# A change to a kernel

A Trainium2 kernel in Tile for eight cores. Each change is traced through the code before it is run; then its result is given, and at the end why.

## The inputs

From the reference program:

~~~python
kernel_name = 'mk_conv_preact_d2_conv_nchw256_d268d0'
~~~

The reference program's inputs, by name, type and shape, before any split over the cores:

~~~text
x: bfloat16 [32, 256, 32, 32]
L0_conv_weight: bfloat16 [256, 256, 3, 3]
L0_conv_bias: bfloat16 [256]
L1_conv_w1: bfloat16 [64, 256]
L1_conv_bn_gamma: bfloat16 [64]
L1_conv_bn_beta: bfloat16 [64]
L1_conv_bn_mean: bfloat16 [64]
L1_conv_bn_var: bfloat16 [64]
L1_conv_w2: bfloat16 [784, 64]
L1_conv_b2: bfloat16 [784]
~~~

## The kernel

This version passes the check below.

~~~python
import numpy as np
import concourse.bass as bass
from concourse import mybir
from concourse import replica_groups as RG
from concourse.dve_ops import TENSOR_ADD_SAT
from concourse.libnrt import PhysicalAddress
BF = mybir.dt.bfloat16
F16 = mybir.dt.float16
F32 = mybir.dt.float32
AF = mybir.ActivationFunctionType
ALU = mybir.AluOpType
NI = 4
HW = 1024
RB, CB = 11, 4
NW = RB * CB
PS = 24
Q = 126
FMAX = 65504.0
def input_shard_spec():
    return {"x": (("core_a", "core_b", "hbm"), None, None, None)}
def weave(*streams):
    steps = [(p, n, g) for n, (g, ps) in enumerate(st for st in streams if st) for p in ps]
    for _, _, g in sorted(steps, key=lambda e: (e[0], e[1])):
        next(g, None)
def kernel(tc, ins, outs):
    nc = tc.nc
    out = outs[0]
    x = ins["x"]
    gmat = np.zeros((128, 128), np.float32)
    for c in range(128):
        gmat[c, (c // 8) * 8:(c // 8) * 8 + 8] = 1.0 / 8.0
    par = (np.arange(128) // 16) % 2
    const = np.concatenate([gmat, (par == 0)[:, None], (par == 1)[:, None], np.eye(128)], axis=1).astype(np.float32)
    const_d = nc.inline_tensor(const)
    with tc.tile_pool(name="land", bufs=1, space=bass.MemoryType.DRAM) as dpool, \
            tc.sbuf_pool(name="persist", bufs=1) as pp, \
            tc.sbuf_pool(name="work", bufs=2) as wk, \
            tc.psum_pool(name="ps_cv", bufs=2) as ps_cv, \
            tc.psum_pool(name="ps_gen", bufs=4) as ps_gen, \
            tc.psum_pool(name="ps_c", bufs=1) as ps_c:
        land = [dpool.tile([8, 256, HW], BF, name=f"land{i}") for i in range(NI)]
        xt = [pp.tile([128, 2, HW], BF, name=f"x{i}") for i in range(NI)]
        with tc.collective(replica_groups=[list(range(8))], shared_outs=[l[:] for l in land], sems=2 * NI + 2) as cc:
            def xload(i):
                nc.scalar.dma_start(out=xt[i][:], in_=x[i].rearrange("(h c) y w -> c h (y w)", h=2))
            cst = pp.tile([128, 258], F32, name="cst")
            wpool_cm = tc.sbuf_pool(name="wload", bufs=1)
            wpool = wpool_cm.__enter__()
            wraw = [wpool.tile([128, 2304], BF, name=f"wraw{i}") for i in range(2)]
            wq = [wpool.tile([128, 2304], F16, name=f"wq{i}") for i in range(2)]
            wv = ins["L0_conv_weight"]
            for h in range(2):
                nc.sync.dma_start(out=xt[0][:, h, :], in_=x[0, 128 * h:128 * h + 128].rearrange("c y w -> c (y w)"))
            nc.scalar.dma_start(out=cst[:], in_=const_d[:])
            for oh in range(2):
                nc.sync.dma_start(out=wraw[oh][:], in_=wv[oh * 128:(oh + 1) * 128].rearrange("o c i j -> o (c i j)"))
            w1raw = pp.tile([128, 256], BF, name="w1raw")
            w2raw = pp.tile([98, 8, 128], BF, name="w2raw")
            b2raw = pp.tile([16, 49], BF, name="b2raw")
            cbb = pp.tile([128, 2], BF, name="cbb")
            bnb = pp.tile([128, 4], BF, name="bnb")
            ae = [pp.tile([128, 2, 34, 2, 17], F16, name=f"ae{i}") for i in range(2)]
            V = [pp.tile([128, 2, 4, 34, 16], F16, name=f"V{i}") for i in range(2)]
            zpad = [pp.tile([128, 2, CB, 39, 14], BF, name=f"zpad{i}") for i in range(2)]
            yt = [pp.tile([128, CB, 33, 8], BF, name=f"yt{i}") for i in range(2)]
            wp = pp.tile([128, 16, 168], BF, name="wp")
            bp = pp.tile([16, 168], BF, name="bp")
            xw = [pp.tile([128, 3, 4, CB, 128], BF, name=f"xw{k}") for k in range(2)]
            with nc.allow_non_contiguous_dma(reason="small parameter loads"):
                nc.sync.dma_start(out=cbb[:], in_=ins["L0_conv_bias"].rearrange("(h c) -> c h", h=2))
                for d in range(2):
                    nc.sync.dma_start(out=w2raw[:, :, 64 * d:64 * d + 64],
                                      in_=ins["L1_conv_w2"].rearrange("(t r) o -> r t o", r=98))
                    nc.sync.dma_start(out=w1raw[64 * d:64 * d + 64, :], in_=ins["L1_conv_w1"][:, :])
                for d in range(2):
                    for n, nm in enumerate(("bn_gamma", "bn_beta", "bn_mean", "bn_var")):
                        nc.sync.dma_start(out=bnb[64 * d:64 * d + 64, n:n + 1],
                                          in_=ins["L1_conv_" + nm].rearrange("(c o) -> c o", o=1))
                nc.sync.dma_start(out=b2raw[:], in_=ins["L1_conv_b2"].rearrange("(g k) -> g k", g=16))
            for k in range(2):
                for r in (0, 33):
                    nc.gpsimd.memset(ae[k][:, :, r], 0.0)
                nc.gpsimd.memset(ae[k][:, :, 1:33, 1, 0:1], 0.0)
                nc.gpsimd.memset(ae[k][:, :, 1:33, 0, 0:1], 0.0)
                nc.gpsimd.memset(ae[k][:, :, 1:33, :, 16:17], 0.0)
            nc.gpsimd.memset(wp[:], 0.0)
            nc.gpsimd.memset(bp[:], 0.0)
            for k in range(2):
                for h in range(2):
                    nc.gpsimd.memset(zpad[k][:, h, :, 0:3], 0.0)
                    nc.gpsimd.memset(zpad[k][:, h, :, 35:39], 0.0)
                    nc.gpsimd.memset(zpad[k][:, h, 0, 3:35, 0:3], 0.0)
                    nc.gpsimd.memset(zpad[k][:, h, 3, 3:35, 11:14], 0.0)
                nc.gpsimd.memset(yt[k][:, :, 32, :], 0.0)
                nc.gpsimd.memset(xw[k][64:128, 1, 3], 0.0)
            gm = cst[:, 0:128]
            m0, m1 = cst[:, 128:129], cst[:, 129:130]
            idf = cst[:, 130:258]
            warmw = pp.tile([128, 512], BF, name="warmw")
            nc.vector.memset(warmw[:], 0.0)
            eps = pp.tile([128, 2], F32, name="eps")
            nc.vector.memset(eps[:, 0:1], 1e-5)
            nc.vector.memset(eps[:, 1:2], 0.25e-5)
            warm = pp.tile([128, 1], F32, name="warm")
            nc.scalar.activation(warm[:], eps[:, 0:1], AF.Sqrt)
            ident = pp.tile([128, 128], BF, name="ident")
            nc.vector.tensor_copy(ident[:], idf)
            idq = {}
            for v in (0.5, 0.25, -0.25):
                idq[v] = pp.tile([128, 128], F16, name=f"idq{len(idq)}")
                nc.vector.tensor_scalar(idq[v][:], idf, v, None, ALU.mult)
            cbias = pp.tile([128, 2], F32, name="cbias")
            def stats(src, tag, var_scale, eps_col, sc):
                st = wk.tile([128, 2, 2, 6], F32, name="st" + tag)
                mv = wk.tile([128, 2, 2], F32, name="mv" + tag)
                for h in range(2):
                    for k in range(2):
                        nc.vector.bn_stats(st[:, h, k, :], src[:, h, 512 * k:512 * k + 512])
                    yield
                for h in range(2):
                    nc.vector.bn_aggr(mv[:, h, :], st[:, h, :, :])
                sq = wk.tile([128, 2], F32, name="sq" + tag)
                nc.vector.tensor_tensor(sq[:], mv[:, :, 0], mv[:, :, 0], ALU.mult)
                nc.vector.tensor_tensor(mv[:, :, 1], mv[:, :, 1], sq[:], ALU.add)
                yield
                ps = ps_gen.tile([128, 512], F32, name="gen")
                nc.tensor.matmul(ps[:, 0:4], gm, mv[:].rearrange("p h s -> p (h s)"), start=True, stop=True)
                yield
                gv = wk.tile([128, 2, 2], F32, name="gv" + tag)
                nc.vector.tensor_copy(gv[:].rearrange("p h s -> p (h s)"), ps[:, 0:4])
                nc.vector.tensor_tensor(sq[:], gv[:, :, 0], gv[:, :, 0], ALU.mult)
                nc.vector.tensor_tensor(sq[:], gv[:, :, 1], sq[:], ALU.subtract)
                nc.vector.tensor_scalar(sq[:], sq[:], 0.0, None, ALU.max)
                nc.scalar.activation(sq[:], sq[:], AF.Sqrt, bias=eps[:, eps_col:eps_col + 1], scale=var_scale)
                yield
                nc.vector.reciprocal(sc[:, :, 0], sq[:])
                nc.vector.scalar_tensor_tensor(sc[:, :, 1], gv[:, :, 0], -1.0, sc[:, :, 0], ALU.mult, ALU.mult)
                yield
            U = [pp.tile([128, 24, 128], F16, name=f"U{oh}") for oh in range(2)]
            TAPS = (((0, 0.5),), ((0, 0.25), (1, 0.25), (2, 0.25)), ((0, 0.25), (1, -0.25), (2, 0.25)), ((2, 0.5),))
            combos = [(k, ch, i) for k in range(4) for ch in range(2) for i in range(3)]
            def clip_steps(oh):
                for q in range(2):
                    sl = slice(1152 * q, 1152 * q + 1152)
                    nc.vector.tensor_scalar(wq[oh][:, sl], wraw[oh][:, sl], FMAX, -FMAX, ALU.min, ALU.max)
            def prep_conv_w(oh):
                wvw = wq[oh][:].rearrange("o (c t) -> o c t", t=9)
                for n0 in range(0, 24, 4):
                    ps = ps_gen.tile([128, 4, 128], F32, name="gen")
                    for u in range(4):
                        k, ch, i = combos[n0 + u]
                        for m, (j, v) in enumerate(TAPS[k]):
                            nc.tensor.matmul(ps[:, u, :], wvw[:, ch * 128:ch * 128 + 128, 3 * i + j], idq[v][:],
                                             start=(m == 0), stop=(m == len(TAPS[k]) - 1))
                    if (n0 // 4) % 2:
                        nc.vector.tensor_copy(U[oh][:, n0:n0 + 4, :], ps[:])
                    else:
                        nc.scalar.copy(U[oh][:, n0:n0 + 4, :], ps[:])
                    yield
            w1T = pp.tile([128, 2, 128], BF, name="w1T")
            bnsc = pp.tile([128, 2], F32, name="bnsc")
            ab = pp.tile([Q, 16, PS], BF, name="ab")
            def prep_involution():
                ps = ps_gen.tile([128, 4, 256], BF, name="gen")
                for h in range(2):
                    nc.tensor.transpose(ps[:, 0, h * 128:h * 128 + 128], w1raw[:, h * 128:h * 128 + 128], ident[:])
                nc.vector.tensor_copy(w1T[:].rearrange("p h o -> p (h o)"), ps[:, 0, :])
                yield
                ps = ps_gen.tile([128, 1024], BF, name="gen")
                for t in range(8):
                    nc.tensor.transpose(ps[:, 98 * t:98 * t + 98], w2raw[:, t, :], ident[0:98, 0:98])
                nc.vector.tensor_copy(wp[:].rearrange("p g (a b) -> p g a b", b=14)[:, :, 2:9, 7:14],
                                      ps[:, 0:784].rearrange("p (g i j) -> p g i j", g=16, i=7))
                nc.vector.tensor_copy(bp[:].rearrange("p (a b) -> p a b", b=14)[:, 2:9, 7:14],
                                      b2raw[:].rearrange("g (i j) -> g i j", i=7))
                yield
                ps = ps_gen.tile([128, 512], F32, name="gen")
                for r in range(3):
                    for s in range(8):
                        off = 14 * (2 - r) + 7 - s
                        nc.tensor.matmul(ps[0:Q, (r * 8 + s) * 16:(r * 8 + s) * 16 + 16],
                                         bp[:, off:off + Q], ident[0:16, 0:16], start=True, stop=True)
                nc.vector.tensor_copy(ab[:].rearrange("p g s -> p s g"), ps[0:Q, 0:384].rearrange("p (s g) -> p s g", g=16))
                bnf = pp.tile([128, 4], F32, name="bnf")
                nc.vector.tensor_copy(bnf[:], bnb[:])
                sd = pp.tile([128, 2], F32, name="sd")
                nc.scalar.activation(sd[:, 0:1], bnf[:, 3:4], AF.Sqrt, bias=eps[:, 0:1])
                nc.vector.reciprocal(sd[:, 1:2], sd[:, 0:1])
                nc.vector.tensor_tensor(bnsc[:, 0:1], bnf[:, 0:1], sd[:, 1:2], ALU.mult)
                nc.vector.tensor_tensor(sd[:, 0:1], bnf[:, 2:3], bnsc[:, 0:1], ALU.mult)
                nc.vector.tensor_tensor(bnsc[:, 1:2], bnf[:, 1:2], sd[:, 0:1], ALU.subtract)
                yield
            xbs = {}
            def pre_steps(i):
                X = xt[i]
                e = ae[i % 2]
                sc = wk.tile([128, 2, 2], F32, name="sca")
                yield from stats(X, "a", 0.25, 1, sc)
                for h in range(2):
                    xr = X[:, h, :].rearrange("p (y w e) -> p y w e", y=32, e=2)
                    for par_ in range(2):
                        o = e[:, h, 1:33, 1 - par_, par_:par_ + 16]
                        nc.scalar.activation(o, xr[:, :, :, par_], AF.Identity, bias=sc[:, h, 1:2], scale=sc[:, h, 0:1])
                yield
                E0, E1 = e[:, :, :, 0, 0:16], e[:, :, :, 0, 1:17]
                O0, O1 = e[:, :, :, 1, 0:16], e[:, :, :, 1, 1:17]
                for k, (a, b, op) in enumerate(((E0, E1, ALU.subtract), (O0, E1, ALU.add), (E1, O0, ALU.subtract), (O1, O0, ALU.subtract))):
                    eng = nc.vector if k < (3 if i == 0 else 2) else nc.gpsimd
                    eng.tensor_tensor(V[i % 2][:, :, k], a, b, op)
                yield
                xb = wk.tile([128, 2, HW], F32, name="xb")
                xbs[i] = xb
                for h in range(2):
                    nc.scalar.activation(xb[:, h, :], X[:, h, :], AF.Identity, bias=cbias[:, h:h + 1])
                yield
            def w16(a):
                return a.rearrange("p (a b) -> p a b", a=16)
            def conv_steps(i, oh):
                X = xt[i]
                v = V[i % 2]
                def finish(rh, bank, c1, t):
                    u = wk.tile([128, 256], F32, name="u")
                    q = wk.tile([128, 16, 16, 2], F16, name="q")
                    nc.vector.custom_op(TENSOR_ADD_SAT, out=q[:, :, :, 0], in0=w16(t[:]), in1=w16(bank[1][:, 0, :]), s0=FMAX, s1=-FMAX)
                    nc.vector.tensor_tensor(u[:], c1[:], bank[1][:, 0, :], ALU.subtract)
                    nc.vector.custom_op(TENSOR_ADD_SAT, out=q[:, :, :, 1], in0=w16(u[:]), in1=w16(bank[1][:, 1, :]), s0=FMAX, s1=-FMAX)
                    sl = slice(512 * rh, 512 * rh + 512)
                    nc.gpsimd.tensor_tensor(X[:, oh, sl], q[:].rearrange("p a b c -> p (a b c)"), xbs[i][:, oh, sl], ALU.add)
                todo = None
                for rh in range(2):
                    bank = [ps_cv.tile([128, 2, 256], F32, name="cv") for _ in range(2)]
                    for b in range(2):
                        for k in (2 * b, 2 * b + 1):
                            for n in range(6):
                                ch, ti = divmod(n, 3)
                                nc.tensor.matmul(bank[b][:, k % 2, :], U[oh][:, 6 * k + n, :],
                                                 v[:, ch, k, 16 * rh + ti:16 * rh + ti + 16, :],
                                                 start=(n == 0), stop=(n == 5))
                        if b == 0:
                            if todo:
                                finish(*todo)
                        else:
                            c1 = wk.tile([128, 256], F32, name="c1")
                            t = wk.tile([128, 256], F32, name="t")
                            nc.scalar.copy(c1[:], bank[0][:, 1, :])
                            nc.vector.tensor_tensor(t[:], bank[0][:, 0, :], c1[:], ALU.add)
                            todo = (rh, bank, c1, t)
                        yield
                finish(*todo)
                yield
            def mid_steps(i):
                X = xt[i]
                zp = zpad[i % 2]
                y = yt[i % 2]
                sc = wk.tile([128, 2, 2], F32, name="scb")
                yield from stats(X, "b", 1.0, 0, sc)
                for hh in range(2):
                    xr = X[:, hh, :].rearrange("p (y w) -> p y w", y=32)
                    for cb in range(CB):
                        lo, hi = max(0, 8 * cb - 3), min(32, 8 * cb + 11)
                        o = zp[:, hh, cb, 3:35, lo - 8 * cb + 3:hi - 8 * cb + 3]
                        eng = nc.gpsimd if (hh == 1 and i > 0) else nc.vector
                        eng.tensor_scalar(o, xr[:, :, lo:hi], sc[:, hh, 0:1], sc[:, hh, 1:2], ALU.mult, ALU.add)
                yield
                for rh in range(2):
                    ps = ps_gen.tile([128, 512], F32, name="gen")
                    for hh in range(2):
                        nc.tensor.matmul(ps[:], w1T[:, hh, :], zp[:, hh, :, 3 + 16 * rh:19 + 16 * rh, 3:11],
                                         start=(hh == 0), stop=(hh == 1))
                    nc.scalar.activation(y[:, :, 16 * rh:16 * rh + 16, :], ps[:].rearrange("p (c y w) -> p c y w", c=CB, y=16),
                                         AF.Relu, bias=bnsc[:, 1:2], scale=bnsc[:, 0:1])
                    yield
            def win_steps(i, h, xwt):
                zp = zpad[i % 2]
                for bp2 in range(2):
                    px = ps_gen.tile([128, 2, CB, 128], BF, name="gen")
                    for u in range(2):
                        blk = 2 * bp2 + u
                        for cb in range(CB):
                            nc.tensor.transpose(px[0:Q, u, cb, :], zp[:, h, cb, 9 * blk:9 * blk + 9, :].rearrange("p a b -> p (a b)"), ident[:])
                    yield
                    nc.vector.tensor_copy(xwt[0:Q, 0, 2 * bp2:2 * bp2 + 2], px[0:Q])
                    if bp2 == 0:
                        yield
                nc.sync.dma_start(out=xwt[0:84, 1, 0:4], in_=xwt[42:126, 0, 0:4])
                nc.sync.dma_start(out=xwt[84:126, 1, 0:3], in_=xwt[0:42, 0, 1:4])
                nc.sync.dma_start(out=xwt[0:42, 2, 0:3], in_=xwt[84:126, 0, 0:3])
                nc.sync.dma_start(out=xwt[42:126, 2, 0:3], in_=xwt[0:84, 0, 1:4])
                yield
            def gen_steps(i, h, A, split):
                y = yt[i % 2]
                yv = y[:].rearrange("o cb (rb r) s -> o r s rb cb", r=3)
                Af = A[:].rearrange("q g s w -> q (g s) w")
                chunks = [(k, min(11, 192 - k)) for k in range(0, 192, 11)]
                for c0 in range(0, len(chunks), 4):
                    quad = chunks[c0:c0 + 4]
                    tiles = [ps_gen.tile([128, 11, NW], F32, name="gen") for _ in quad]
                    for p0 in range(0, len(quad), 2):
                        for j in range(11):
                            for u in range(2):
                                k0, n = quad[p0 + u]
                                if j >= n:
                                    continue
                                g, s = divmod(k0 + j, PS)
                                r, s = divmod(s, 8)
                                lo = 64 * u
                                off = 14 * (2 - r) + 7 - s
                                nc.tensor.matmul(tiles[p0 + u][:, j, :], wp[lo:lo + 64, 8 * h + g, off:off + 128],
                                                 yv[lo:lo + 64, r, s, :, :], start=True, stop=True)
                    for u, (k0, n) in enumerate(quad):
                        if split and u in (1, 3) and c0 in (0, 8, 12):
                            nc.vector.tensor_copy(Af[:, k0:k0 + n, :], tiles[u][0:Q, 0:n, :])
                        else:
                            nc.scalar.copy(Af[:, k0:k0 + n, :], tiles[u][0:Q, 0:n, :])
                    yield
            def con_steps(i, h, A, xwt):
                X = xt[i]
                for r0 in range(0, RB, 4):
                    rbs = range(r0, min(r0 + 4, RB))
                    pc = ps_c.tile([128, 2, 2, 8, 32], F32, name="pc")
                    for rb in rbs:
                        b, rr = divmod(rb - r0, 2)
                        for cb in range(CB):
                            w = rb * CB + cb
                            ops = [(pc[32 * t:32 * t + 32, b, :, 3 * rr:3 * rr + 3, 8 * cb:8 * cb + 8],
                                    xwt[0:Q, rb % 3, rb // 3, cb, 32 * t:32 * t + 32]) for t in range(4)]
                            for t, (o, l) in enumerate(ops):
                                nc.tensor.matmul(o, l, ab[:, 8 * h + 2 * t:8 * h + 2 * t + 2, :], start=True, stop=False,
                                                 tile_position=(0, 32 * t))
                            for t, (o, l) in enumerate(ops):
                                nc.tensor.matmul(o, l, A[:, 2 * t:2 * t + 2, :, w], start=False, stop=True,
                                                 tile_position=(0, 32 * t))
                    yield
                    tt = wk.tile([128, 2, 192], F32, name="tt")
                    pv = [pc[:, :, g2, 0:6, :].rearrange("p b r c -> p b (r c)") for g2 in range(2)]
                    if r0 + 4 <= RB:
                        pieces = [(slice(0, 2), 192, 96 * r0)]
                    else:
                        pieces = [(slice(0, 1), 192, 96 * r0), (slice(1, 2), 64, 96 * r0 + 192)]
                    for bs, n, px0 in pieces:
                        nb = bs.stop - bs.start
                        xs = X[:, h, px0:px0 + nb * n].rearrange("p (b n) -> p b n", b=nb)
                        nc.vector.scalar_tensor_tensor(tt[:, bs, 0:n], pv[0][:, bs, 0:n], m0, xs, ALU.mult, ALU.add)
                        nc.vector.scalar_tensor_tensor(xs, pv[1][:, bs, 0:n], m1, tt[:, bs, 0:n], ALU.mult, ALU.add)
                    yield
            ov = out.rearrange("(r i) c y w -> i r c (y w)", i=NI)
            def exchange(sends, collects):
                def cut(t, piece):
                    _, c0, cn, p0, pn, _ = piece
                    return t[c0:c0 + cn, p0:p0 + pn]
                def mine(piece):
                    i, c0, cn, p0, pn, _ = piece
                    if cn == 256:
                        return xt[i][:, :, p0:p0 + pn]
                    return xt[i][:, c0 // 128, p0:p0 + pn]
                def split(t, piece):
                    return t.rearrange("(h p) x -> p h x", h=2) if piece[2] == 256 else t
                for arm in tc.SwitchCoreId([mybir.EngineType.Pool], n=128):
                    r = arm.logical % 8
                    base = arm.logical - r
                    phys = [RG.logical_to_physical_core_id(base + c, 0) for c in range(8)]
                    pa = PhysicalAddress.from_phys(phys[0], node_id=0)
                    if r != 0:
                        mask = RG.get_dma_mask_from_physical(arm.pa.phys, phys[0])
                        for pc in sends:
                            cc.remote_dma(split(cut(land[pc[0]][r], pc), pc), mine(pc), remote_sem=cc.sems[pc[5]],
                                          pid=pa.pnc, routing_id=pa.rid, dma_engine_mask=mask)
                    else:
                        cc.wait_entry_barrier(synchronizes=[l[:] for l in land])
                        tot = sum(bin(RG.get_dma_mask_from_physical(phys[c], phys[0])).count("1") for c in range(1, 8))
                        for pc in sends:
                            nc.gpsimd.dma_start(split(cut(ov[pc[0], 0], pc), pc), mine(pc))
                        for pc in collects:
                            i, c0, cn, p0, pn, sm = pc
                            cc.wait_inc(cc.sems[sm], tot, acquire=[land[i][:, c0:c0 + cn, p0:p0 + pn]])
                            nc.gpsimd.dma_start(ov[i, 1:8, c0:c0 + cn, p0:p0 + pn], land[i][1:8, c0:c0 + cn, p0:p0 + pn])
            pieces = [(n // 2, 128 * (n % 2), 128, 0, HW, n) for n in range(2 * NI - 1)]
            last = [(NI - 1, 128, 128, 384 * k, min(384, HW - 384 * k), 2 * NI - 1 + k) for k in range(3)]
            def move(n):
                exchange([pieces[n]], [pieces[n - 1]] if n else [])
                yield
            apool_box = []
            def drain(g):
                for _ in g:
                    pass
            def warm_pe(n):
                ps = ps_gen.tile([128, 512], F32, name="gen")
                for _ in range(n):
                    nc.tensor.matmul(ps[:], warmw[:, 0:128], warmw[:], start=True, stop=True)
            def body():
                warm_pe(9)
                pre0 = pre_steps(0)
                next(pre0)
                next(pre0)
                clip_steps(0)
                next(pre0)
                next(pre0)
                next(pre0)
                next(pre0)
                next(pre0)
                weave((prep_conv_w(0), (1, 2, 3, 4, 5, 6)), (pre0, (3.5,)))
                xload(1)
                clip_steps(1)
                nc.vector.tensor_copy(cbias[:], cbb[:])
                next(pre0)
                pre1 = pre_steps(1)
                weave((conv_steps(0, 0), (0, 2, 4, 6, 8)), (prep_conv_w(1), (1, 1.5, 3, 3.5, 5, 5.5)),
                      (pre1, (4.2, 5.2, 6.1, 6.2, 7.8, 7.9)))
                xload(2)
                wpool_cm.__exit__(None, None, None)
                apool_box.append(tc.sbuf_pool(name="abuf", bufs=3, reuse_waits="tile"))
                apool = apool_box[0].__enter__()
                weave((conv_steps(0, 1), (0, 2, 4, 6, 8)), (pre1, (1.2, 3.2, 5.2)), (prep_involution(), (2.4, 4.4, 6.4)))
                xload(3)
                weave((conv_steps(1, 0), (0, 2, 4, 6, 8)), (mid_steps(0), (1.1, 1.2, 2.1, 2.2, 4.2, 4.3, 4.9, 8.2, 8.3)))
                prev = None
                for s in range(2 * NI):
                    i, h = divmod(s, 2)
                    A = apool.tile([Q, 8, PS, NW], BF, name="A")
                    unit = s + 3
                    cv = conv_steps(*divmod(unit, 2)) if unit < 2 * NI else None
                    pre = pre_steps(unit // 2 + 1) if (unit % 2 == 1 and unit // 2 + 1 < NI) else None
                    mid = mid_steps(i + 1) if (h == 1 and i + 1 < NI) else None
                    weave((gen_steps(i, h, A, s >= 5), (0, 2, 4, 6, 8)),
                          cv and (cv, (0.5, 2.5, 4.5, 6.5, 8.5)),
                          prev and (con_steps(*prev), (0.8, 1.5, 2.8, 3.5, 4.8, 5.5)),
                          (win_steps(i, h, xw[h]), (0.7, 1.6, 2.6, 3.2)),
                          pre and (pre, (0.2, 1.2, 1.4, 2.55, 3.3, 3.9, 4.2, 5.2, 7)),
                          mid and (mid, (0.2, 1.2, 1.4, 2.55, 3.3, 3.9, 4.2, 7.1, 7.2)),
                          s and (move(s - 1), (6,)))
                    prev = (i, h, A, xw[h])
                con = con_steps(*prev)
                for k in range(3):
                    next(con)
                    next(con)
                    exchange([last[k]], [last[k - 1]] if k else pieces[-1:])
                exchange([], [last[-1]])
            with tc.manual_schedule():
                body()
            apool_box[0].__exit__(None, None, None)
~~~

## The check

Each version is built for the chip and then run in the instruction-level simulator with its race detector on. The run must end, and the outputs must be finite and agree with the reference within bounds. A version can fail by a data race, a semaphore race, a deadlock, NaN or inf, wrong values, a read of memory that it has not written, or a refusal by the build. The simulator fills memory that was never written with NaN and refuses most reads of bytes that still belong to an earlier tile. Tile gives a tile its slot at its first write; tiles of one tag take their slots in the order in which the code first writes them, while other ready work may be reordered; a deadlock over slots is found when the kernel is built. The race detector takes semaphore waits and drains, with what follows from them, as order. Queue order serves between TensorE's matmuls and transposes, except in the row-tile case below; on another engine it does not order a compute instruction's write after an earlier compute instruction's read, whatever the distance. It also counts as data races, when nothing orders them, two engines on one PSUM bank and 32-partition quadrant, reads included; two matmuls from different row tiles of one tiling mode into one bank and quadrant; and two Pool instructions in which different Q7 cores both read or both write the same 16 partitions, the cores being counted from each operand's start partition. A wait on an engine's compute instruction covers its earlier compute instructions. Most reads of SBUF or PSUM bytes last written under another tensor's name are refused, padding included.

## Change 1, to the kernel above

~~~diff
--- before.py
+++ after.py
@@ -201,7 +201,7 @@
                     for par_ in range(2):
                         o = e[:, h, 1:33, 1 - par_, par_:par_ + 16]
                         nc.scalar.activation(o, xr[:, :, :, par_], AF.Identity, bias=sc[:, h, 1:2], scale=sc[:, h, 0:1])
-                yield
+                        yield
                 E0, E1 = e[:, :, :, 0, 0:16], e[:, :, :, 0, 1:17]
                 O0, O1 = e[:, :, :, 1, 0:16], e[:, :, :, 1, 1:17]
                 for k, (a, b, op) in enumerate(((E0, E1, ALU.subtract), (O0, E1, ALU.add), (E1, O0, ALU.subtract), (O1, O0, ALU.subtract))):
@@ -211,8 +211,8 @@
                 xb = wk.tile([128, 2, HW], F32, name="xb")
                 xbs[i] = xb
                 for h in range(2):
-                    nc.scalar.activation(xb[:, h, :], X[:, h, :], AF.Identity, bias=cbias[:, h:h + 1])
-                yield
+                    nc.gpsimd.tensor_scalar(xb[:, h, :], X[:, h, :], cbias[:, h:h + 1], None, ALU.add)
+                    yield
             def w16(a):
                 return a.rearrange("p (a b) -> p a b", a=16)
             def conv_steps(i, oh):
@@ -398,19 +398,18 @@
                 next(pre0)
                 next(pre0)
                 next(pre0)
-                weave((prep_conv_w(0), (1, 2, 3, 4, 5, 6)), (pre0, (3.5,)))
+                weave((prep_conv_w(0), (1, 2, 3, 4, 5, 6)), (pre0, (1.5, 2.5, 3.5, 4.5, 4.6)))
                 xload(1)
                 clip_steps(1)
                 nc.vector.tensor_copy(cbias[:], cbb[:])
-                next(pre0)
                 pre1 = pre_steps(1)
                 weave((conv_steps(0, 0), (0, 2, 4, 6, 8)), (prep_conv_w(1), (1, 1.5, 3, 3.5, 5, 5.5)),
-                      (pre1, (4.2, 5.2, 6.1, 6.2, 7.8, 7.9)))
+                      (pre0, (1.1, 1.2)), (pre1, (4.2, 5.2, 6.1, 6.2, 7.8, 7.9)))
                 xload(2)
                 wpool_cm.__exit__(None, None, None)
                 apool_box.append(tc.sbuf_pool(name="abuf", bufs=3, reuse_waits="tile"))
                 apool = apool_box[0].__enter__()
-                weave((conv_steps(0, 1), (0, 2, 4, 6, 8)), (pre1, (1.2, 3.2, 5.2)), (prep_involution(), (2.4, 4.4, 6.4)))
+                weave((conv_steps(0, 1), (0, 2, 4, 6, 8)), (pre1, (1.2, 2.2, 3.2, 4.2, 5.2, 5.4, 5.6)), (prep_involution(), (2.4, 4.4, 6.4)))
                 xload(3)
                 weave((conv_steps(1, 0), (0, 2, 4, 6, 8)), (mid_steps(0), (1.1, 1.2, 2.1, 2.2, 4.2, 4.3, 4.9, 8.2, 8.3)))
                 prev = None
@@ -425,7 +424,7 @@
                           cv and (cv, (0.5, 2.5, 4.5, 6.5, 8.5)),
                           prev and (con_steps(*prev), (0.8, 1.5, 2.8, 3.5, 4.8, 5.5)),
                           (win_steps(i, h, xw[h]), (0.7, 1.6, 2.6, 3.2)),
-                          pre and (pre, (0.2, 1.2, 1.4, 2.55, 3.3, 3.9, 4.2, 5.2, 7)),
+                          pre and (pre, (0.2, 1.2, 1.4, 2.55, 3.3, 3.9, 4.2, 4.55, 6.2, 6.3, 6.55, 6.6, 6.7)),
                           mid and (mid, (0.2, 1.2, 1.4, 2.55, 3.3, 3.9, 4.2, 7.1, 7.2)),
                           s and (move(s - 1), (6,)))
                     prev = (i, h, A, xw[h])
~~~

### Trace

1. The hunks in order.
 - Hunk 1, `pre_steps`: the `yield` after the four `nc.scalar.activation(o, ...)` writes into `ae[i % 2]` moves into the `par_` loop. It now fires four times instead of once.
 - Hunk 2, `pre_steps`: each half of `xb` is written by `nc.gpsimd.tensor_scalar(..., cbias[:, h:h + 1], None, ALU.add)` instead of a ScalarE Identity. The `yield` moves into the `h` loop, so two instead of one. Tag `xb` of pool `work`, tile `cbias`.
 - Hunk 3, `body` start: pre0 gets `(1.5, 2.5, 3.5, 4.5, 4.6)` in the first weave. The lone `next(pre0)` after the `cbias` copy goes, and `(pre0, (1.1, 1.2))` joins the `conv_steps(0, 0)` weave. pre1's second list grows from three to seven entries.
 - Hunk 4, main loop: the `pre` list grows from nine to thirteen entries.

2. The length of `pre_steps` comes first, since every list depends on it. `stats` yields twice in `for h in range(2)`, once after `tensor_tensor(mv[:, :, 1], ...)`, once after the matmul, once after `AF.Sqrt`, once after the `scalar_tensor_tensor`: 6. In the old text the activations gave yield 7, the V operations yield 8, `xb` yield 9. In the new text activations give 7, 8, 9, 10; V gives 11; xb h=0 gives 12; xb h=1 gives 13. The total is 13.

3. Do the lists match 13? The main loop has 0.2, 1.2, 1.4, 2.55, 3.3, 3.9, 4.2, 4.55, 6.2, 6.3, 6.55, 6.6, 6.7, which is 13. For pre1 there are 6 entries in the `conv_steps(0, 0)` weave and 7 in the next: 13. For pre0 there are the direct calls, then 5, then 2. The direct calls are two before `clip_steps(0)` and five after it; the hunk shows the last three of them as context and removes none of them. So 7 + 5 + 2 = 14, one more than needed. The surplus call is itself harmless, because `weave` uses `next(g, None)`. Its effect is that each earlier piece comes one call sooner than a 13-call plan would have it.

4. pre0 by hand.
 - Calls 1 to 6: `stats`, ending with `sc` written.
 - Call 7: the activation for h=0, par_=0.
 - The weave sorts `prep_conv_w(0)` at 1, 2, 3, 4, 5, 6 with pre0 at 1.5, 2.5, 3.5, 4.5, 4.6.
 - 1.5, call 8: h=0, par_=1.
 - 2.5, call 9: h=1, par_=0.
 - 3.5, call 10: h=1, par_=1.
 - 4.5, call 11: the four V operations, three on VectorE and one on GpSimd, since i == 0.
 - 4.6, call 12: `xb = wk.tile(...)`, then `nc.gpsimd.tensor_scalar(xb[:, 0, :], X[:, 0, :], cbias[:, 0:1], None, ALU.add)`.

5. Who writes `cbias` before call 12? The tile is made by `cbias = pp.tile([128, 2], F32, name="cbias")`. Its sole writer in the printed kernel is `nc.vector.tensor_copy(cbias[:], cbb[:])`. That line stands after the first weave, after `xload(1)` and `clip_steps(1)`. The DMA fills `cbb`, a different bf16 tile, so it does not put anything into `cbias`. In the passing code the only `xb` build of pre0 was the `next(pre0)` directly below the copy; that call was removed, and with it went the read-after-write relation for half 0.

6. Could dependency tracking or reordering repair this? The dependencies come from the access history in traced order. At call 12 that history holds no write of `cbias`, so the Pool instruction gets no wait on the VectorE copy. The later copy instead sees an earlier read of the same bytes, which is a write-after-read edge: it must come after the Pool read. The body is also under `tc.manual_schedule()`. Thus the read precedes the write on every schedule, and the 4 bytes per partition at `cbias[:, 0:1]` hold no value written under that name.

7. What would the value do? With unwritten memory set to NaN, `xb[:, 0, :]` of image 0 becomes NaN, and `finish` in `conv_steps(0, 0)` adds `xbs[0][:, 0, sl]` into `X`. NaN in an output is a consequence, though; the unwritten read comes earlier. If the build itself objects to a tile read before its first write gave it a slot, that is also this same fault met sooner.

8. Is the new operand legal otherwise? `tensor_scalar` on GpSimd takes X (bf16, SBUF), a [128,1] fp32 SBUF scalar and an fp32 SBUF output. GpSimd cannot access PSUM by the Trainium skill's GPSIMD page, and none of these operands is there. The two new Pool instructions read and write the same partitions core by core, all their operands starting at partition 0, so between these two each Q7 core meets only its own 16.

9. Half 1 of image 0: call 13 at 1.1 of the `conv_steps(0, 0)` weave, after the `cbias` copy; call 14 at 1.2 ends the generator. The first `finish` of `conv_steps(0, 0)` is issued at position 4 and touches `X[:, 0, ...]` only, so the half-1 read of `X` comes before any write to that half. `conv_steps(0, 1)` reads `xb[:, 1]` in the next weave. That half is ordered.

10. Image 1 and later. pre1 reaches V by 5.2 of the `conv_steps(0, 1)` weave (entries 1.2, 2.2, 3.2, 4.2 are activations), and both xb halves by 5.6; `conv_steps(1, 0)` follows in the next weave. In the loop, s=0 builds `xb` of image 2 at 6.6 and 6.7 and s=1 runs `conv_steps(2, 0)`. Tag `xb` has two slots: image 2 reuses image 0's, whose last reader was `conv_steps(0, 1)`, already issued. V[0] at 6.55 likewise follows the readers of image 0. The same holds for image 3 at s=2 against image 1, whose last conv unit ran at s=0.

11. Weighing: the only fault is the read of `cbias[:, 0:1]` at weave position 4.6 ahead of its sole write. It is certain on every schedule, caused by seven direct calls plus five entries where only four more pieces (calls 8 to 11) could run before the copy. The forecast is a refused read of never-written memory; the NaN it would spread ranks after it, and a refusal at build time is the less likely form.

Verdict before the run: it reads memory that it has not written, or goes out of bounds (chance of passing: 3 in 100).

### Result

The version read memory that it had not written, or went out of bounds.

~~~text
concourse.bass_interp.WorkerFailure: Worker process crashed during simulation: 1 (exit code 1), 2 (exit code 1), 3 (exit code 1), 4 (exit code 1), 5 (exit code 1), 6 (exit code 1), 7 (exit code 1), 8 (exit code 1)
Worker 1 raised RuntimeError: Attempt to read data for sbuf tensor cbias_214 (id: 39) accessed memory that's uninitialized
(The other workers' errors are in this exception's `raised`, and on stderr.)
~~~

## Why change 1 failed

Another version passed the same check. Against the failing version:

~~~diff
--- before.py
+++ after.py
@@ -398,7 +398,7 @@
                 next(pre0)
                 next(pre0)
                 next(pre0)
-                weave((prep_conv_w(0), (1, 2, 3, 4, 5, 6)), (pre0, (1.5, 2.5, 3.5, 4.5, 4.6)))
+                weave((prep_conv_w(0), (1, 2, 3, 4, 5, 6)), (pre0, (1.5, 2.5, 3.5, 3.6)))
                 xload(1)
                 clip_steps(1)
                 nc.vector.tensor_copy(cbias[:], cbb[:])
~~~

The message names `cbias`, and in the printed kernel one line writes that tile: `nc.vector.tensor_copy(cbias[:], cbb[:])`, which `body` issues after the first weave. The new `pre_steps` has 13 pieces: six from `stats`, four activations, one for V, two for `xb`. Seven direct `next(pre0)` calls run pieces 1 to 7. The first weave's five entries then run pieces 8 to 12. Piece 12, at 4.6, is `nc.gpsimd.tensor_scalar(xb[:, 0, :], X[:, 0, :], cbias[:, h:h + 1], None, ALU.add)` with h = 0, traced before the copy. No earlier write exists for it to wait on, so the Pool instruction reads bytes never written.

In the first kernel that weave had one pre0 entry, piece 8 (V), and the removed `next(pre0)` built `xb` directly after the copy.

The repair's `(1.5, 2.5, 3.5, 3.6)` runs pieces 8 to 11 only. Both `xb` pieces then fall to `(pre0, (1.1, 1.2))`, after the copy. This cures the order rather than silencing the check.

The deciding rule, from the check's terms and the message, is that most reads of unwritten memory are refused, this Pool `tensor_scalar`'s read of `cbias` among them. A chip would be harmed too, by the code: half 0 of image 0 would receive whatever those bytes held instead of the conv bias, and `finish` adds it into `X`. Not run on a chip.

The trace in hindsight. The forecast was right. Step 5 decided it, resting on the counts of steps 2 to 4: 13 pieces, seven direct calls, five entries, so piece 12 at 4.6 precedes the only write of `cbias`.

Step 3 is loose. The 14th call does nothing, as it says; but its "each earlier piece comes one call sooner" holds, against the repair, only for pieces 12 and 13. The extra entry 4.6 is exactly what pulls piece 12 ahead of the copy. The repair drops one entry, giving 7 + 4 + 2 = 13.

The result settles step 7's doubt: the simulator refused the read, so neither NaN nor a build refusal came first. The passing version keeps the Pool `xb` lines and the longer lists for pre1 and the main loop, which supports steps 8 to 10.

To carry over. When a generator's yields are split and its call lists rewritten, number the pieces and run the calls by hand, then check that each piece reading a tile written in the driver between two weaves still falls after that write.
